# A change to a kernel

A Trainium2 kernel in Tile. Each change is traced through the code before it is run; then its result is given, and at the end why.

## The inputs

From the reference program:

~~~python
kernel_name = 'mk_prb_d1_jaxref_r4_e43d69'
_drawn_inputs = setup_inputs
def setup_inputs(seed: int=0):
    np.random.seed(seed)
    _w = jnp.asarray
    def _L0_attn_setup():
        import jax, jax.numpy as jnp
        import numpy as np
        import math
        D_MODEL = 256
        NUM_HEADS = 16
        D_HEAD = D_MODEL // NUM_HEADS
        N_FREQ = D_HEAD // 2 + 1
        COMPRESSION_RATIO = 0.5
        def _spectral_filter(t, mask):
            tf = jnp.fft.rfft(t, axis=-1)
            tf = tf * mask
            return jnp.fft.irfft(tf, n=t.shape[-1], axis=-1).astype(t.dtype)
        key = jax.random.key(seed)
        k_x, k_qkv, k_out, k_b, k_m = jax.random.split(key, 5)
        B, S = (2, 512)
        x = jax.random.normal(k_x, (B, S, D_MODEL), dtype=jnp.float32)
        w_qkv = jax.random.normal(k_qkv, (D_MODEL, 3 * D_MODEL), dtype=jnp.float32) / math.sqrt(D_MODEL)
        w_out = jax.random.normal(k_out, (D_MODEL, D_MODEL), dtype=jnp.float32) / math.sqrt(D_MODEL)
        b_out = jax.random.normal(k_b, (D_MODEL,), dtype=jnp.float32) * 0.01
        init_logit = math.log(COMPRESSION_RATIO / (1.0 - COMPRESSION_RATIO))
        mask_logits = init_logit + 0.1 * jax.random.normal(k_m, (N_FREQ,), dtype=jnp.float32)
        return {'x': x, 'w_qkv': w_qkv, 'w_out': w_out, 'b_out': b_out, 'mask_logits': mask_logits}
    _L0_attn_in = _L0_attn_setup()
    def _L0_ffn_setup():
        import jax, jax.numpy as jnp
        import numpy as np
        import math
        BETA = 0.9
        THRESHOLD = 1.0
        NUM_STEPS = 5
        ALPHA = 2.0
        @jax.custom_vjp
        def spike_fn(u):
            return (u > 0).astype(u.dtype)
        def _spike_fwd(u):
            return (spike_fn(u), u)
        def _spike_bwd(u, g):
            s = jnp.pi / 2.0 * ALPHA * u
            return (g * (ALPHA / 2.0) / (1.0 + s * s),)
        spike_fn.defvjp(_spike_fwd, _spike_bwd)
        key = jax.random.key(seed)
        k1, k2, k3 = jax.random.split(key, 3)
        n_embd = 256
        x = jax.random.normal(k1, (4, 512, n_embd), dtype=jnp.float32)
        W_fc = jax.random.normal(k2, (4 * n_embd, n_embd), dtype=jnp.float32) / math.sqrt(n_embd)
        W_proj = jax.random.normal(k3, (n_embd, 4 * n_embd), dtype=jnp.float32) / math.sqrt(4 * n_embd)
        return {'x': x, 'W_fc': W_fc, 'W_proj': W_proj}
    _L0_ffn_in = _L0_ffn_setup()
    _d = {'L0_attn_x': _L0_attn_in['x'], 'L0_attn_w_qkv': _L0_attn_in['w_qkv'], 'L0_attn_w_out': _L0_attn_in['w_out'], 'L0_attn_b_out': _L0_attn_in['b_out'], 'L0_attn_mask_logits': _L0_attn_in['mask_logits'], 'L0_ffn_W_fc': _L0_ffn_in['W_fc'], 'L0_ffn_W_proj': _L0_ffn_in['W_proj']}
    _x0 = _d['L0_attn_x']
    _d['L0_attn_x'] = jax.random.normal(jax.random.fold_in(jax.random.key(seed), 1), (2, 2048, 256), dtype=_x0.dtype)
    del _x0
    return _d
def setup_inputs(seed=0):
    import zlib
    import numpy as np
    out = dict(_drawn_inputs(seed))
    spreads = {}
    factors = {'L0_attn_b_out': 7.009, 'L0_attn_mask_logits': 35.705}
    for name, (base, spread) in spreads.items():
        noise = np.random.default_rng([zlib.crc32(name.encode()), seed]).standard_normal(out[name].shape)
        drawn = base * np.exp(spread * noise) if base else spread * noise
        out[name] = jnp.asarray(drawn.astype(out[name].dtype))
    for name, factor in factors.items():
        out[name] = (out[name] * factor).astype(out[name].dtype)
    return out
~~~

## The kernel

This version passes the check below.

~~~python
from contextlib import ExitStack
import concourse.bass as bass
import concourse.tile as tile
from concourse import mybir
from concourse.bass import ds
from concourse.masks import make_identity
from concourse._compat import with_exitstack
F32 = mybir.dt.float32
F32R = mybir.dt.float32r
BF16 = mybir.dt.bfloat16
I32 = mybir.dt.int32
AF = mybir.ActivationFunctionType
ALU = mybir.AluOpType
AX = mybir.AxisListType
PSUM = bass.MemoryType.PSUM
DRAM = bass.MemoryType.DRAM
P = 128
B, S, D = 2, 2048, 256
H, DH = 16, 16
FF = 4 * D
NBLK = B * S // 512
NFP = FF // 256
VW = H * 17 + 15
EPS = 1e-5
MSLACK = 0.505
MLIMIT_BITS = 0x42000000
@with_exitstack
def tile_spectral_attention_spiking_ffn(
    ctx: ExitStack,
    tc: tile.TileContext,
    x: bass.AP,
    wqk_t: bass.AP,
    wv: bass.AP,
    w_out: bass.AP,
    b_out: bass.AP,
    logits: bass.AP,
    wfc_t: bass.AP,
    wpr_t: bass.AP,
    dft: bass.AP,
    pick: bass.AP,
    blk: bass.AP,
    out: bass.AP,
):
    nc = tc.nc
    V, A, G, T, SP = nc.vector, nc.scalar, nc.gpsimd, nc.tensor, nc.sync
    ORDERED = {T.engine, A.engine, V.engine}
    def f(t):
        return t.bitcast(F32)
    const = ctx.enter_context(tc.tile_pool(name="const", bufs=1))
    dram = ctx.enter_context(tc.tile_pool(name="dram", bufs=1, space=DRAM))
    ps2 = ctx.enter_context(tc.tile_pool(name="ps2", bufs=3, space=PSUM))
    ps1 = ctx.enter_context(tc.tile_pool(name="ps1", bufs=1, space=PSUM))
    def psum2():
        return ps2.tile([P, 2, 512], F32, tag="ps2", name="ps2")
    def psum1(tag):
        return ps1.tile([P, 512], F32, tag=tag, name=tag)
    qkh = [dram.tile([4 * P, S], F32, tag=f"qkh{b}", name=f"qkh{b}") for b in range(B)]
    qkl = [dram.tile([4 * P, S], F32, tag=f"qkl{b}", name=f"qkl{b}") for b in range(B)]
    mhl = [dram.tile([H, 2, S], F32, tag=f"mhl{b}", name=f"mhl{b}") for b in range(B)]
    xtd = dram.tile([D, B * S], F32, tag="xtd", name="xtd")
    resd = dram.tile([B * S, D], F32, tag="resd", name="resd")
    atd = [[dram.tile([H, DH + 1, 1024], F32, tag=f"atd{b}{h}", name=f"atd{b}{h}") for h in range(2)]
           for b in range(B)]
    ident = const.tile([P, P], F32, tag="ident", name="ident")
    make_identity(nc, ident)
    vaug = [const.tile([P, S // P, VW], F32, tag=f"vaug{b}", name=f"vaug{b}") for b in range(B)]
    bias_o = const.tile([P, D], F32, tag="bias_o", name="bias_o")
    wo_h = const.tile([P, 2, D], F32R, tag="wo_h", name="wo_h")
    wo_l = const.tile([P, 2, D], F32R, tag="wo_l", name="wo_l")
    wfc_h = const.tile([P, 2, FF], F32R, tag="wfc_h", name="wfc_h")
    wfc_l = const.tile([P, 2, FF], F32R, tag="wfc_l", name="wfc_l")
    wpr_h = const.tile([P, 8, D], F32R, tag="wpr_h", name="wpr_h")
    wpr_l = const.tile([P, 8, D], F32R, tag="wpr_l", name="wpr_l")
    y0 = [const.tile([P, 512], F32, tag=f"y0{i}", name=f"y0{i}") for i in range(2)]
    qst = [const.tile([P, 1024], F32R, tag=f"qst{i}", name=f"qst{i}") for i in range(2)]
    kst = [const.tile([P, S], F32R, tag=f"kst{i}", name=f"kst{i}") for i in range(2)]
    wa = tc.alloc_tile_pool(name="wa", bufs=1)
    wk = tc.alloc_tile_pool(name="wk", bufs=2)
    def load_x(n):
        t = wk.tile([P, 4, D], F32, tag="x", name="x", bufs=3)
        SP.dma_start(t[:], x[n * 512:(n + 1) * 512, :].rearrange("(t p) d -> p t d", p=P))
        return t
    ordered = tc.manual_schedule(engines=ORDERED)
    ordered.__enter__()
    xs = {0: load_x(0)}
    lg = wa.tile([9, 1], F32, tag="lg", name="lg")
    A.dma_start(lg[:], logits[:])
    pk = wa.tile([9, P], F32, tag="pk", name="pk")
    A.dma_start(pk[:], pick[:])
    gd = wa.tile([P, P], F32, tag="gd", name="gd")
    A.dma_start(gd[:], dft[:])
    wraw = wk.tile([P, 4, D], F32, tag="h0", name="wraw")
    SP.dma_start(wraw[:], wqk_t.rearrange("(m p) d -> p m d", p=P))
    bkf = wa.tile([P, 32], F32, tag="bkf", name="bkf")
    A.dma_start(bkf[:], blk[:])
    A.activation(lg[:], lg[:], AF.Exp, scale=-1.0)
    V.tensor_scalar(lg[:], lg[:], 1.0, None, ALU.add)
    V.reciprocal(lg[:], lg[:])
    pm = psum1("acc")
    T.matmul(pm[:, 0:1], pk[:], lg[:], start=True, stop=True)
    mg = wa.tile([P, P], F32, tag="mg", name="mg")
    mk = wa.tile([P, 1], F32, tag="mk", name="mk")
    V.tensor_copy(mk[:], pm[:, 0:1])
    V.tensor_scalar(mg[:], gd[:], mk[:], None, ALU.mult)
    pm = psum1("misc")
    T.matmul(pm[:, :P], gd[:], mg[:], start=True, stop=True)
    cf = wa.tile([P, P], F32, tag="cf", name="cf")
    V.tensor_copy(cf[:], pm[:, :P])
    bk = wa.tile([P, 32], BF16, tag="bk", name="bk")
    V.tensor_copy(bk[:], bkf[:])
    wqk_h = wa.tile([P, 2, 512], F32R, tag="wqk_h", name="wqk_h")
    wqk_l = wa.tile([P, 2, 512], F32R, tag="wqk_l", name="wqk_l")
    pw = psum2()
    for c in range(2):
        for m in range(4):
            T.matmul(pw[:, c, m * P:(m + 1) * P], wraw[:, m, c * P:(c + 1) * P], cf[:],
                     start=(m == 0), stop=(m == 3), skip_group_check=True)
    A.copy(wqk_h[:], pw[:])
    V.tensor_tensor(wqk_l[:], pw[:], f(wqk_h[:]), ALU.subtract)
    def load_split(src, hi, lo):
        raw = wk.tile([P, 4, D], F32, tag="h0", name="wraw").rearrange("p a b -> p (a b)")
        raw = raw[:, :src.shape[1] * src.shape[2]].rearrange("p (a b) -> p a b", a=src.shape[1])
        SP.dma_start(raw, src)
        A.copy(hi, raw)
        G.tensor_tensor(lo, raw, f(hi), ALU.subtract)
    wv_h = wa.tile([P, 2, D], F32R, tag="wv_h", name="wv_h")
    wv_l = wa.tile([P, 2, D], F32R, tag="wv_l", name="wv_l")
    def layernorm(n):
        xt = xs.pop(n)
        st = wk.tile([P, 4, 6], F32, tag="st", name="st")
        mv = wk.tile([P, 4, 2], F32, tag="mv", name="mv")
        for t in range(4):
            V.bn_stats(st[:, t, :], xt[:, t, :])
            V.bn_aggr(mv[:, t, :], st[:, t, :])
        sm = wk.tile([P, 4, 4], F32, tag="sm", name="sm")
        var, rt, t1, nm = sm[:, 0, :], sm[:, 1, :], sm[:, 2, :], sm[:, 3, :]
        V.tensor_scalar(var, mv[:, :, 1], EPS, None, ALU.add)
        A.activation(rt, var, AF.Sqrt)
        V.tensor_scalar(nm, mv[:, :, 0], -1.0, None, ALU.mult)
        V.reciprocal(rt, rt)
        V.tensor_tensor(t1, rt, rt, ALU.mult)
        V.tensor_tensor(t1, t1, var, ALU.mult)
        V.tensor_scalar(t1, t1, -0.5, 1.5, ALU.mult, ALU.add)
        V.tensor_tensor(rt, rt, t1, ALU.mult)
        for t in range(4):
            (V if n == 0 else G).tensor_scalar(xt[:, t, :], xt[:, t, :], nm[:, t:t + 1], rt[:, t:t + 1],
                            ALU.add, ALU.mult)
        return xt
    def transpose_x(n, xt):
        pt = psum2()
        for c in range(2):
            for t in range(4):
                T.transpose(pt[:, c, t * P:(t + 1) * P], xt[:, t, c * P:(c + 1) * P], ident[:])
        xh = wk.tile([P, 2, 512], F32R, tag="xh", name="xh")
        xl = wk.tile([P, 2, 512], F32R, tag="xl", name="xl")
        A.copy(xh[:], pt[:])
        V.tensor_tensor(xl[:], pt[:], f(xh[:]), ALU.subtract)
        if n < NBLK - 1:
            xf = wk.tile([P, 2, 512], F32, tag="xf", name="xf", bufs=1)
            G.tensor_tensor(xf[:], f(xh[:]), f(xl[:]), ALU.add)
            SP.dma_start(xtd[:, n * 512:(n + 1) * 512].rearrange("(c p) t -> p c t", p=P), xf[:])
        return xh, xl
    nq = {}
    fm = wa.tile([64, B], F32, tag="fm", name="fm")
    def qk(n, xh, xl):
        b, blkn = n // 4, n % 4
        sq = wk.tile([P, 4, 512], BF16, tag="sq", name="sq", bufs=1)
        for o in range(2):
            pq = psum2()
            for i in range(2):
                m = 2 * o + i
                k = 0
                for c in range(2):
                    for w, r in ((wqk_h, xh), (wqk_l, xh), (wqk_h, xl)):
                        T.matmul(pq[:, i, :], w[:, c, m * P:(m + 1) * P], r[:, c, :],
                                 start=(k == 0), stop=(k == 5))
                        k += 1
            hi = wk.tile([P, 2, 512], F32R, tag="qh", name="qh", bufs=3)
            lo = wk.tile([P, 2, 512], F32R, tag="ql", name="ql", bufs=3)
            A.copy(hi[:], pq[:])
            A.activation(sq[:, 2 * o:2 * o + 2, :], pq[:], AF.Square)
            V.tensor_tensor(lo[:], pq[:], f(hi[:]), ALU.subtract)
            for dst, src in ((qkh[b], hi), (qkl[b], lo)):
                SP.dma_start(
                    dst[o * 256:(o + 1) * 256, blkn * 512:(blkn + 1) * 512].rearrange(
                        "(m p) t -> p m t", p=P), f(src[:]))
        return sq
    def norms(n, sq):
        b, blkn = n // 4, n % 4
        if blkn == 0:
            nq[b] = (wa.tile([64, 4, 512], F32, tag="nq", name="nq"),
                     wa.tile([P, 4], F32, tag=f"nm{b}", name="nm"))
        pn = psum1("acc")
        for m in range(4):
            T.matmul(pn[m * 32:(m + 1) * 32, :], bk[:], sq[:, m, :], start=True, stop=True)
        V.tensor_copy(nq[b][0][:, blkn, :], pn[0:64, :])
        V.tensor_reduce(nq[b][1][:, blkn:blkn + 1], pn[:], AX.X, ALU.max)
    def offsets(b):
        nqb, nmb = nq[b]
        top = wk.tile([P, 2], F32, tag="top", name="top")
        V.tensor_reduce(top[:, 0:1], nmb[:], AX.X, ALU.max)
        pk1 = psum1("acc")
        T.matmul(pk1[0:64, 0:1], ident[:, 64:128], top[:, 0:1], start=True, stop=True)
        V.tensor_copy(top[0:64, 1:2], pk1[0:64, 0:1])
        V.tensor_scalar(fm[:, b:b + 1], top[0:64, 0:1], top[0:64, 1:2], MSLACK, ALU.add, ALU.mult)
        m = nqb.rearrange("p a b -> p (a b)")
        for j in range(2):
            part = m[:, j * 1024:(j + 1) * 1024]
            G.tensor_scalar(part, part, top[0:64, 1:2], MSLACK, ALU.add, ALU.mult)
            hi = wk.tile([P, 2, 512], F32R, tag="qh", name="mh", bufs=3).rearrange("p a b -> p (a b)")
            lo = wk.tile([P, 2, 512], F32R, tag="ql", name="ml", bufs=3).rearrange("p a b -> p (a b)")
            G.tensor_scalar(hi[0:64], part, 1.0, 0.0, ALU.mult, ALU.add)
            G.tensor_tensor(lo[0:64], part, f(hi[0:64]), ALU.subtract)
            for o in range(2):
                for c, src in enumerate((hi, lo)):
                    SP.dma_start(mhl[b][o * 8:(o + 1) * 8, c, j * 1024:(j + 1) * 1024],
                                 f(src[o * 32:o * 32 + 8, :]))
    def vproj(n, xh, xl):
        b, blkn = n // 4, n % 4
        pv = psum2()
        for t in range(4):
            k = 0
            for c in range(2):
                for w, r in ((wv_h, xh), (wv_l, xh), (wv_h, xl)):
                    T.matmul(pv[:, t // 2, (t % 2) * D:(t % 2 + 1) * D],
                             r[:, c, t * P:(t + 1) * P], w[:, c, :],
                             start=(k == 0 and t % 2 == 0), stop=(k == 5 and t % 2 == 1),
                             skip_group_check=True)
                    k += 1
        va = vaug[b][:, blkn * 4:(blkn + 1) * 4, :H * 17].rearrange(
            "p t (h d) -> p t h d", d=17)[:, :, :, :DH]
        A.copy(va, pv.rearrange("p a (t h d) -> p (a t) h d", t=2, d=DH))
    def fc(xh, xl, fp):
        ph = psum2()
        for i in range(2):
            k = 0
            fo = (2 * fp + i) * P
            for c in range(2):
                for w, r in ((wfc_h, xh), (wfc_l, xh), (wfc_h, xl)):
                    T.matmul(ph[:, i, :], w[:, c, fo:fo + P], r[:, c, :],
                             start=(k == 0), stop=(k == 5))
                    k += 1
        h = wk.tile([P, 2, 512], F32, tag="h0", name="h")
        hh = wk.tile([P, 2, 512], F32R, tag="qh", name="hh", bufs=3)
        hl = wk.tile([P, 2, 512], F32R, tag="ql", name="hl", bufs=3)
        A.activation(h[:], ph[:], AF.Relu)
        V.tensor_tensor(h[:], h[:], h[:], ALU.mult)
        A.copy(hh[:], h[:])
        V.tensor_tensor(hl[:], h[:], f(hh[:]), ALU.subtract)
        return hh, hl
    def proj(yb, fp, hh, hl):
        for t in range(4):
            for i in range(2):
                fo = 2 * fp + i
                for k, (h, w) in enumerate(((hh, wpr_h), (hh, wpr_l), (hl, wpr_h))):
                    T.matmul(yb[t // 2][:, (t % 2) * D:(t % 2 + 1) * D],
                             h[:, i, t * P:(t + 1) * P], w[:, fo, :],
                             start=(fo == 0 and k == 0 and t % 2 == 0),
                             stop=(fo == 7 and k == 2 and t % 2 == 1),
                             skip_group_check=True)
    groups = [(b, hf, pr) for b in range(B) for hf in range(2) for pr in range(H // 2)]
    def load_offsets(gi):
        b, hf, pr = groups[gi]
        for i in range(2):
            SP.dma_start(f(qst[gi % 2][i * 64 + 48:i * 64 + 50, :]),
                         mhl[b][2 * pr + i, :, hf * 1024:(hf + 1) * 1024])
    def load_stacks(gi):
        b, hf, pr = groups[gi]
        q, k = f(qst[gi % 2][:]), f(kst[gi % 2][:])
        for i in range(2):
            r = (2 * pr + i) * DH
            for j, (qs, ks) in enumerate(((qkh[b], qkh[b]), (qkl[b], qkh[b]), (qkh[b], qkl[b]))):
                o = i * 64 + j * DH
                SP.dma_start(q[o:o + DH, :], qs[r:r + DH, hf * 1024:(hf + 1) * 1024])
                SP.dma_start(k[o:o + DH, :], ks[256 + r:256 + r + DH, :])
    xs[1] = load_x(1)
    xn = {0: layernorm(0)}
    load_split(wv.rearrange("(c p) n -> p c n", p=P), wv_h[:], wv_l[:])
    xs[2] = load_x(2)
    xn[1] = layernorm(1)
    for b in range(B):
        G.memset(vaug[b][:, :, H * 17:], 1.0)
        G.memset(vaug[b][:, :, :H * 17].rearrange("p t (h d) -> p t h d", d=17)[:, :, :, DH], 1.0)
    xt = transpose_x(0, xn.pop(0))
    vproj(0, *xt)
    for n in range(NBLK):
        xh, xl = xt
        if n + 2 < NBLK:
            xn[n + 2] = layernorm(n + 2)
        if n + 3 < NBLK:
            xs[n + 3] = load_x(n + 3)
        if n == NBLK - 2:
            A.preload_act_table(AF.Exp)
        sq = qk(n, xh, xl)
        if n + 1 < NBLK:
            xt = transpose_x(n + 1, xn.pop(n + 1))
        if n > 0:
            vproj(n, xh, xl)
        norms(n, sq)
        if n == 0:
            for i in range(2):
                G.memset(f(qst[i][:]), 0.0)
                G.memset(f(kst[i][:]), -1.0)
        if n in (1, 2):
            c = n - 1
            load_split(wfc_t[c * P:(c + 1) * P, :].rearrange("p (c f) -> p c f", c=1),
                       wfc_h[:, c:c + 1, :], wfc_l[:, c:c + 1, :])
        if n in (3, 4):
            c = n - 3
            load_split(wpr_t[c * 512:(c + 1) * 512, :].rearrange("(f p) d -> p f d", p=P),
                       wpr_h[:, 4 * c:4 * c + 4, :], wpr_l[:, 4 * c:4 * c + 4, :])
        if n == 5:
            load_split(w_out.rearrange("(c p) n -> p c n", p=P), wo_h[:], wo_l[:])
            SP.dma_start(bias_o[:], b_out.partition_broadcast(P))
        if n == 3:
            offsets(0)
            load_stacks(0)
            load_offsets(0)
    pend = [(0, *fc(*xt, 0))]
    offsets(1)
    pend.append((1, *fc(*xt, 1)))
    fx = wa.tile([64, 2], F32, tag="fx", name="fx")
    V.tensor_reduce(fx[:, 0:1], fm[:], AX.X, ALU.max)
    pf = psum1("misc")
    T.transpose(pf[0:1, 0:64], fx[:, 0:1], ident[0:64, 0:64])
    V.tensor_reduce(fx[0:1, 1:2], pf[0:1, 0:64], AX.X, ALU.max)
    pend.append((2, *fc(*xt, 2)))
    top = nc.values_load(fx[0:1, 1:2].bitcast(I32))
    yb = [psum1("acc"), psum1("misc")]
    proj(yb, *pend.pop(0))
    pend.append((3, *fc(*xt, 3)))
    while pend:
        proj(yb, *pend.pop(0))
    for i in range(2):
        V.tensor_copy(y0[i][:], yb[i][:])
    ordered.__exit__(None, None, None)
    wk.release()
    wa.release()
    with tc.If(top > MLIMIT_BITS):
        with tc.tile_pool(name="gp", bufs=1) as gp:
            q = gp.tile([P, S], F32R, tag="q", name="q")
            k = gp.tile([P, S], F32R, tag="k", name="k")
            mx = gp.tile([P, S // P, 2], F32, tag="mx", name="mx")
            mm = gp.tile([P, S // P], F32, tag="mm", name="mm")
            mmh = gp.tile([P, S // P], F32R, tag="mmh", name="mmh")
            mml = gp.tile([P, S // P], F32R, tag="mml", name="mml")
            V.memset(f(q[:]), 0.0)
            V.memset(f(k[:]), 0.0)
            for b in range(B):
                with tc.For_i(0, H, 1) as h:
                    for j, (qs, ks) in enumerate(((qkh, qkh), (qkl, qkh), (qkh, qkl))):
                        SP.dma_start(f(q[j * DH:(j + 1) * DH, :]), qs[b][ds(h * DH, DH), :])
                        SP.dma_start(f(k[j * DH:(j + 1) * DH, :]), ks[b][ds(h * DH + 256, DH), :])
                    for t in range(S // P):
                        for c in range(2):
                            pp = psum2()
                            for i in range(2):
                                kc = (2 * c + i) * 512
                                T.matmul(pp[:, i, :], q[:, t * P:(t + 1) * P], k[:, kc:kc + 512],
                                         start=True, stop=True)
                            V.tensor_reduce(mx[:, t, c:c + 1], pp[:], AX.XY, ALU.max)
                    V.tensor_reduce(mm[:], mx[:], AX.X, ALU.max)
                    V.tensor_copy(mmh[:], mm[:])
                    V.tensor_tensor(mml[:], mm[:], f(mmh[:]), ALU.subtract)
                    for c, src in enumerate((mmh, mml)):
                        with nc.allow_non_contiguous_dma(reason="row maxima"):
                            SP.dma_start(mhl[b][ds(h, 1), c, :].rearrange("o (t p) -> p (o t)", p=P),
                                         f(src[:]))
        load_offsets(0)
    wb = ctx.enter_context(tc.tile_pool(name="wb", bufs=2))
    ctx.enter_context(tc.manual_schedule(engines=ORDERED))
    prob, acc = {}, {}
    dve = []
    def scores(k, j):
        gi, c = divmod(k, S // P)
        sc = psum2()
        for i in range(2):
            r = slice(i * 64, (i + 1) * 64)
            T.matmul(sc[:, i, :], kst[gi % 2][r, c * P:(c + 1) * P],
                     qst[gi % 2][r, j * 512:(j + 1) * 512], start=True, stop=True)
        p = wb.tile([P, 2, 512], F32, tag="prob", name="prob", bufs=8)
        A.activation(p[:], sc[:], AF.Exp)
        prob[k, j] = p
    def values(k):
        gi, c = divmod(k, S // P)
        b, hf, pr = groups[gi]
        if c == 0:
            acc[gi] = psum1("acc")
        for j in range(2):
            p = prob.pop((k, j))
            for i in range(2):
                ct = 2 * j + i
                h = 2 * pr + i
                T.matmul(acc[gi][ct * 32:(ct + 1) * 32, :], vaug[b][:, c, h * 17:h * 17 + 32],
                         p[:, i, :], start=(c == 0), stop=(c == S // P - 1))
        if c == S // P - 1:
            o = wb.tile([P, 512], F32, tag="o", name="o")
            V.tensor_copy(o[:], acc.pop(gi)[:])
            for ct in range(4):
                j, i = divmod(ct, 2)
                SP.dma_start(atd[b][hf][2 * pr + i, :, j * 512:(j + 1) * 512],
                             o[ct * 32:ct * 32 + DH + 1, :])
            done.add(gi)
    done, stored = set(), set()
    def spikes(s, y):
        xx = wb.tile([P, 2, D], F32, tag="xx", name="xx")
        SP.dma_start(xx[:], x[s * 256:(s + 1) * 256, :].rearrange("(t p) d -> p t d", p=P))
        xv = xx.rearrange("p t d -> p (t d)")
        n = wb.tile([P, 512], F32, tag="n", name="n", bufs=1)
        st = {"mem": y}
        def first():
            V.tensor_scalar(n[:], y[:], 1.0, None, ALU.is_gt)
        def charge():
            st["u"] = wb.tile([P, 512], F32, tag="u", name="u", bufs=1)
            V.scalar_tensor_tensor(st["u"][:], st["mem"][:], 0.9, y[:], ALU.mult, ALU.add)
        def reset():
            nm = wb.tile([P, 512], F32, tag="mem", name="mem")
            V.scalar_tensor_tensor(nm[:], st["mem"][:], 1.0, st["u"][:], ALU.is_gt, ALU.subtract,
                                   reverse1=True)
            st["mem"] = nm
        def count():
            V.scalar_tensor_tensor(n[:], st["mem"][:], 1.0, n[:], ALU.is_gt, ALU.add)
        def last():
            V.scalar_tensor_tensor(xv, n[:], 0.2, xv, ALU.mult, ALU.add)
        def store():
            V.tensor_tensor(xx[:], xx[:], bias_o.unsqueeze(1).to_broadcast([P, 2, D]), ALU.add)
            SP.dma_start(resd[s * 256:(s + 1) * 256, :].rearrange("(t p) d -> p t d", p=P), xx[:])
            stored.add(s)
        return [first] + [charge, reset, count] * 4 + [last, store]
    def load_xt(s):
        t = wb.tile([P, 2, 256], F32, tag="xt", name="xt")
        SP.dma_start(t[:], xtd[:, s * 256:(s + 1) * 256].rearrange("(c p) t -> p c t", p=P))
        return t
    def split(t):
        xh = wb.tile([P, 2, 256], F32R, tag="xh", name="xh", bufs=1)
        xl = wb.tile([P, 2, 256], F32R, tag="xl", name="xl", bufs=1)
        G.tensor_scalar(xh[:], t[:], 1.0, 0.0, ALU.mult, ALU.add)
        G.tensor_tensor(xl[:], t[:], f(xh[:]), ALU.subtract)
        return xh, xl
    xtn = {}
    def feed_forward(s, nxt):
        if s not in xtn:
            xtn[s] = split(load_xt(s))
        xh, xl = xtn.pop(s)
        if nxt is not None:
            raw = load_xt(nxt)
        hs = []
        late = None
        for fp in range(NFP):
            ph = psum1("misc")
            for i in range(2):
                k = 0
                fo = (2 * fp + i) * P
                for c in range(2):
                    for w, r in ((wfc_h, xh), (wfc_l, xh), (wfc_h, xl)):
                        T.matmul(ph[:, i * 256:(i + 1) * 256], w[:, c, fo:fo + P], r[:, c, :],
                                 start=(k == 0 and i == 0), stop=(k == 5 and i == 1),
                                 skip_group_check=True)
                        k += 1
                    if c == 0 or i == 0:
                        yield 3, False
            h = wb.tile([P, 512], F32, tag="h", name="h")
            hh = wb.tile([P, 2, 256], F32R, tag=f"hh{fp}", name="hh", bufs=1)
            hl = wb.tile([P, 2, 256], F32R, tag=f"hl{fp}", name="hl", bufs=1)
            V.tensor_scalar(h[:], ph[:], 0.0, None, ALU.max)
            if late is not None:
                late()
            G.tensor_tensor(h[:], h[:], h[:], ALU.mult)
            G.tensor_scalar(hh.rearrange("p a b -> p (a b)"), h[:], 1.0, 0.0, ALU.mult, ALU.add)
            def late(h=h, hh=hh, hl=hl):
                V.tensor_tensor(hl.rearrange("p a b -> p (a b)"), h[:],
                                f(hh.rearrange("p a b -> p (a b)")), ALU.subtract)
            hs.append((hh, hl))
            yield 3, True
        if nxt is not None:
            xtn[nxt] = split(raw)
        yield from slot()
        yp = psum1("misc")
        for fo in range(8):
            hh, hl = hs[fo // 2]
            for t in range(2):
                for k, (h, w) in enumerate(((hh, wpr_h), (hh, wpr_l), (hl, wpr_h))):
                    T.matmul(yp[:, t * D:(t + 1) * D], h[:, fo % 2, t * P:(t + 1) * P], w[:, fo, :],
                             start=(fo == 0 and k == 0 and t == 0),
                             stop=(fo == 7 and k == 2 and t == 1), skip_group_check=True)
                if fo < 7 or t == 0:
                    yield 3, False
            if fo == 0:
                late()
        y = wb.tile([P, 512], F32, tag="y", name="y")
        V.tensor_copy(y[:], yp[:])
        dve.extend(spikes(s, y))
        yield 3, True
    def load_attention(b, hf, q):
        at = wb.tile([P, 2, 256], F32, tag="at", name="at")
        sm = wb.tile([P, 2, 256], F32, tag="sm", name="sm")
        rs = wb.tile([P, 2, D], F32, tag="rs", name="rs")
        tk = slice(q * 256, (q + 1) * 256)
        for c in range(2):
            src = atd[b][hf][c * 8:(c + 1) * 8, :, tk]
            SP.dma_start(at[:, c, :], src[:, 0:DH, :])
            SP.dma_start(sm[:, c, :], src[:, DH:DH + 1, :].to_broadcast([8, DH, 256]))
        row = b * S + hf * 1024 + q * 256
        SP.dma_start(rs[:], resd[row:row + 256, :].rearrange("(t p) d -> p t d", p=P))
        return at, sm, rs
    def normalize(at, sm):
        ah = wb.tile([P, 2, 256], F32R, tag="ah", name="ah", bufs=1)
        al = wb.tile([P, 2, 256], F32R, tag="al", name="al", bufs=1)
        return ah, al, [
            lambda: V.reciprocal(sm[:], sm[:]),
            lambda: V.tensor_tensor(at[:], at[:], sm[:], ALU.mult),
            lambda: V.tensor_copy(ah[:], at[:]),
            lambda: V.tensor_tensor(al[:], at[:], f(ah[:]), ALU.subtract),
        ]
    def out_proj(b, hf, q, ah, al, rs, po):
        for t in range(2):
            k = 0
            for c in range(2):
                for a, w in ((ah, wo_h), (ah, wo_l), (al, wo_h)):
                    T.matmul(po[:, t * D:(t + 1) * D], a[:, c, t * P:(t + 1) * P], w[:, c, :],
                             start=(k == 0 and t == 0), stop=(k == 5 and t == 1),
                             skip_group_check=True)
                    k += 1
                if t == 0 or c == 0:
                    yield 3, False
        rv = rs.rearrange("p t d -> p (t d)")
        V.tensor_tensor(rv, po, rv, ALU.add)
        row = b * S + hf * 1024 + q * 256
        SP.dma_start(out[row:row + 256, :].rearrange("(t p) d -> p t d", p=P), rs[:])
        yield 3, True
    outs = [(b, hf, q) for b in range(B) for hf in range(2) for q in range(4)]
    ready = []
    def prepare():
        b, hf, q = outs[0]
        if groups.index((b, hf, H // 2 - 1)) not in done or (b * 2 + hf) * 4 + q not in stored:
            return
        at, sm, rs = load_attention(*outs.pop(0))
        ah, al, ops = normalize(at, sm)
        dve[:0] = [lambda: None] * 3 + ops
        ready.append((b, hf, q, ah, al, rs))
    def slot():
        if ready:
            yield from out_proj(*ready.pop(0), psum1("misc")[:])
        if outs:
            prepare()
    def side():
        order = list(range(2 * NBLK - 2))
        for n, s in enumerate(order):
            yield from feed_forward(s, order[n + 1] if n + 1 < len(order) else None)
            yield from slot()
    LAG = 2
    NPAIR = len(groups) * (S // P)
    RATE = 3.0
    for i in range(2):
        dve.extend(spikes(2 * NBLK - 2 + i, y0[i]))
    stream = side()
    credit = 0.0
    for k in range(NPAIR + LAG):
        gi, c = divmod(k, S // P)
        if k < NPAIR:
            if c == 0 and gi + 1 < len(groups):
                load_stacks(gi + 1)
                load_offsets(gi + 1)
            for j in range(2):
                scores(k, j)
            credit += RATE
            while credit > 0 and stream is not None:
                step = next(stream, None)
                if step is None:
                    stream = None
                    break
                credit -= step[0]
                if step[1]:
                    break
        if k >= LAG:
            values(k - LAG)
        if dve:
            dve.pop(0)()
    while stream is not None and next(stream, None) is not None:
        pass
    while dve:
        dve.pop(0)()
    while outs or ready:
        if not ready:
            prepare()
            while dve:
                dve.pop(0)()
        for _ in out_proj(*ready.pop(0), psum2()[:, 0, :]):
            pass
def _constants():
    import numpy as np
    n = np.arange(DH)
    rows, freq = [], []
    for k in range(DH // 2 + 1):
        edge = k in (0, DH // 2)
        rows.append(np.cos(2 * np.pi * k * n / DH) * np.sqrt((1 if edge else 2) / DH))
        freq.append(k)
        if not edge:
            rows.append(np.sin(2 * np.pi * k * n / DH) * np.sqrt(2 / DH))
            freq.append(k)
    dft = np.kron(np.eye(P // DH), np.array(rows)).astype(np.float32)
    pick = np.zeros((DH // 2 + 1, P), np.float32)
    pick[np.tile(freq, P // DH), np.arange(P)] = 0.5
    blk = np.zeros((P, 32), np.float32)
    blk[np.arange(P), np.arange(P) // DH] = 1.0
    return dft, pick, blk
def kernel(L0_attn_x, L0_attn_w_qkv, L0_attn_w_out, L0_attn_b_out, L0_attn_mask_logits,
           L0_ffn_W_fc, L0_ffn_W_proj):
    import numpy as np
    import concourse.bacc as bacc
    from concourse.bass_utils import run_bass_kernel_spmd
    dft, pick, blk = _constants()
    c = np.ascontiguousarray
    wqkv = np.asarray(L0_attn_w_qkv)
    arrays = {
        "x": c(np.asarray(L0_attn_x).reshape(B * S, D)),
        "wqk_t": c(wqkv[:, :2 * D].T),
        "wv": c(wqkv[:, 2 * D:]),
        "w_out": c(np.asarray(L0_attn_w_out)),
        "b_out": c(np.asarray(L0_attn_b_out)),
        "logits": c(np.asarray(L0_attn_mask_logits).reshape(DH // 2 + 1, 1)),
        "wfc_t": c(np.asarray(L0_ffn_W_fc).T),
        "wpr_t": c(np.asarray(L0_ffn_W_proj).T),
        "dft": dft,
        "pick": pick,
        "blk": blk,
    }
    nc = bacc.Bacc("TRN2", target_bir_lowering=False, num_devices=1)
    args = [nc.dram_tensor(n, a.shape, F32, kind="ExternalInput").ap() for n, a in arrays.items()]
    args.append(nc.dram_tensor("out", (B * S, D), F32, kind="ExternalOutput").ap())
    with tile.TileContext(nc) as tc:
        tile_spectral_attention_spiking_ffn(tc, *args)
    r = run_bass_kernel_spmd(nc, [arrays], core_ids=[0])
    return r.results[0]["out"].reshape(B, S, D)
~~~

## The check

Each version is built for the chip and then run in the instruction-level simulator with its race detector on. The run must end, and the outputs must be finite and agree with the reference within bounds. A version can fail by a data race, a semaphore race, a deadlock, NaN or inf, wrong values, a read of memory that it has not written, or a refusal by the build. The simulator fills memory that was never written with NaN and refuses most reads of bytes that still belong to an earlier tile. Tile gives a tile its slot at its first write; tiles of one tag take their slots in the order in which the code first writes them, while other ready work may be reordered; a deadlock over slots is found when the kernel is built.

## Change 1, to the kernel above

~~~diff
--- before.py
+++ after.py
@@ -43,7 +43,7 @@
 ):
     nc = tc.nc
     V, A, G, T, SP = nc.vector, nc.scalar, nc.gpsimd, nc.tensor, nc.sync
-    ORDERED = {T.engine, A.engine, V.engine}
+    ORDERED = {T.engine, A.engine, V.engine, G.engine, SP.engine}
     def f(t):
         return t.bitcast(F32)
     const = ctx.enter_context(tc.tile_pool(name="const", bufs=1))
@@ -91,41 +91,13 @@
     A.dma_start(gd[:], dft[:])
     wraw = wk.tile([P, 4, D], F32, tag="h0", name="wraw")
     SP.dma_start(wraw[:], wqk_t.rearrange("(m p) d -> p m d", p=P))
+    wvr = wk.tile([P, 4, D], F32, tag="h0", name="wraw")
+    SP.dma_start(wvr[:, 0:2, :], wv.rearrange("(c p) n -> p c n", p=P))
+    xs[1] = load_x(1)
     bkf = wa.tile([P, 32], F32, tag="bkf", name="bkf")
-    A.dma_start(bkf[:], blk[:])
-    A.activation(lg[:], lg[:], AF.Exp, scale=-1.0)
-    V.tensor_scalar(lg[:], lg[:], 1.0, None, ALU.add)
-    V.reciprocal(lg[:], lg[:])
-    pm = psum1("acc")
-    T.matmul(pm[:, 0:1], pk[:], lg[:], start=True, stop=True)
-    mg = wa.tile([P, P], F32, tag="mg", name="mg")
-    mk = wa.tile([P, 1], F32, tag="mk", name="mk")
-    V.tensor_copy(mk[:], pm[:, 0:1])
-    V.tensor_scalar(mg[:], gd[:], mk[:], None, ALU.mult)
-    pm = psum1("misc")
-    T.matmul(pm[:, :P], gd[:], mg[:], start=True, stop=True)
-    cf = wa.tile([P, P], F32, tag="cf", name="cf")
-    V.tensor_copy(cf[:], pm[:, :P])
-    bk = wa.tile([P, 32], BF16, tag="bk", name="bk")
-    V.tensor_copy(bk[:], bkf[:])
-    wqk_h = wa.tile([P, 2, 512], F32R, tag="wqk_h", name="wqk_h")
-    wqk_l = wa.tile([P, 2, 512], F32R, tag="wqk_l", name="wqk_l")
-    pw = psum2()
-    for c in range(2):
-        for m in range(4):
-            T.matmul(pw[:, c, m * P:(m + 1) * P], wraw[:, m, c * P:(c + 1) * P], cf[:],
-                     start=(m == 0), stop=(m == 3), skip_group_check=True)
-    A.copy(wqk_h[:], pw[:])
-    V.tensor_tensor(wqk_l[:], pw[:], f(wqk_h[:]), ALU.subtract)
-    def load_split(src, hi, lo):
-        raw = wk.tile([P, 4, D], F32, tag="h0", name="wraw").rearrange("p a b -> p (a b)")
-        raw = raw[:, :src.shape[1] * src.shape[2]].rearrange("p (a b) -> p a b", a=src.shape[1])
-        SP.dma_start(raw, src)
-        A.copy(hi, raw)
-        G.tensor_tensor(lo, raw, f(hi), ALU.subtract)
-    wv_h = wa.tile([P, 2, D], F32R, tag="wv_h", name="wv_h")
-    wv_l = wa.tile([P, 2, D], F32R, tag="wv_l", name="wv_l")
-    def layernorm(n):
+    SP.dma_start(bkf[:], blk[:])
+    xs[2] = load_x(2)
+    def layernorm(n, eng):
         xt = xs.pop(n)
         st = wk.tile([P, 4, 6], F32, tag="st", name="st")
         mv = wk.tile([P, 4, 2], F32, tag="mv", name="mv")
@@ -143,9 +115,34 @@
         V.tensor_scalar(t1, t1, -0.5, 1.5, ALU.mult, ALU.add)
         V.tensor_tensor(rt, rt, t1, ALU.mult)
         for t in range(4):
-            (V if n == 0 else G).tensor_scalar(xt[:, t, :], xt[:, t, :], nm[:, t:t + 1], rt[:, t:t + 1],
-                            ALU.add, ALU.mult)
+            eng.tensor_scalar(xt[:, t, :], xt[:, t, :], nm[:, t:t + 1], rt[:, t:t + 1],
+                              ALU.add, ALU.mult)
         return xt
+    A.activation(lg[:], lg[:], AF.Exp, scale=-1.0)
+    V.tensor_scalar(lg[:], lg[:], 1.0, None, ALU.add)
+    V.reciprocal(lg[:], lg[:])
+    pm = psum1("acc")
+    T.matmul(pm[:, 0:1], pk[:], lg[:], start=True, stop=True)
+    mg = wa.tile([P, P], F32, tag="mg", name="mg")
+    mk = wa.tile([P, 1], F32, tag="mk", name="mk")
+    V.tensor_copy(mk[:], pm[:, 0:1])
+    V.tensor_scalar(mg[:], gd[:], mk[:], None, ALU.mult)
+    pm = psum1("misc")
+    T.matmul(pm[:, :P], gd[:], mg[:], start=True, stop=True)
+    xn = {0: layernorm(0, V)}
+    cf = wa.tile([P, P], F32, tag="cf", name="cf")
+    A.copy(cf[:], pm[:, :P])
+    def split_raw(raw, hi, lo):
+        A.copy(hi, raw)
+        G.tensor_tensor(lo, raw, f(hi), ALU.subtract)
+    def load_split(src, hi, lo):
+        raw = wk.tile([P, 4, D], F32, tag="h0", name="wraw").rearrange("p a b -> p (a b)")
+        raw = raw[:, :src.shape[1] * src.shape[2]].rearrange("p (a b) -> p a b", a=src.shape[1])
+        SP.dma_start(raw, src)
+        return lambda: split_raw(raw, hi, lo)
+    wv_h = wa.tile([P, 2, D], F32R, tag="wv_h", name="wv_h")
+    wv_l = wa.tile([P, 2, D], F32R, tag="wv_l", name="wv_l")
+    bk = wa.tile([P, 32], BF16, tag="bk", name="bk")
     def transpose_x(n, xt):
         pt = psum2()
         for c in range(2):
@@ -155,14 +152,14 @@
         xl = wk.tile([P, 2, 512], F32R, tag="xl", name="xl")
         A.copy(xh[:], pt[:])
         V.tensor_tensor(xl[:], pt[:], f(xh[:]), ALU.subtract)
-        if n < NBLK - 1:
-            xf = wk.tile([P, 2, 512], F32, tag="xf", name="xf", bufs=1)
-            G.tensor_tensor(xf[:], f(xh[:]), f(xl[:]), ALU.add)
-            SP.dma_start(xtd[:, n * 512:(n + 1) * 512].rearrange("(c p) t -> p c t", p=P), xf[:])
         return xh, xl
+    def store_x(n, xh, xl):
+        xf = wk.tile([P, 2, 512], F32, tag="xf", name="xf", bufs=1)
+        G.tensor_tensor(xf[:], f(xh[:]), f(xl[:]), ALU.add)
+        SP.dma_start(xtd[:, n * 512:(n + 1) * 512].rearrange("(c p) t -> p c t", p=P), xf[:])
     nq = {}
     fm = wa.tile([64, B], F32, tag="fm", name="fm")
-    def qk(n, xh, xl):
+    def qk(n, xh, xl, between):
         b, blkn = n // 4, n % 4
         sq = wk.tile([P, 4, 512], BF16, tag="sq", name="sq", bufs=1)
         for o in range(2):
@@ -184,6 +181,8 @@
                 SP.dma_start(
                     dst[o * 256:(o + 1) * 256, blkn * 512:(blkn + 1) * 512].rearrange(
                         "(m p) t -> p m t", p=P), f(src[:]))
+            if o == 0:
+                between()
         return sq
     def norms(n, sq):
         b, blkn = n // 4, n % 4
@@ -195,26 +194,27 @@
             T.matmul(pn[m * 32:(m + 1) * 32, :], bk[:], sq[:, m, :], start=True, stop=True)
         V.tensor_copy(nq[b][0][:, blkn, :], pn[0:64, :])
         V.tensor_reduce(nq[b][1][:, blkn:blkn + 1], pn[:], AX.X, ALU.max)
-    def offsets(b):
-        nqb, nmb = nq[b]
-        top = wk.tile([P, 2], F32, tag="top", name="top")
-        V.tensor_reduce(top[:, 0:1], nmb[:], AX.X, ALU.max)
+    tops = {}
+    def offsets_1(b):
+        tops[b] = wk.tile([P, 2], F32, tag="top", name="top")
+        V.tensor_reduce(tops[b][:, 0:1], nq[b][1][:], AX.X, ALU.max)
+    def offsets_2(b):
+        top = tops[b]
         pk1 = psum1("acc")
         T.matmul(pk1[0:64, 0:1], ident[:, 64:128], top[:, 0:1], start=True, stop=True)
         V.tensor_copy(top[0:64, 1:2], pk1[0:64, 0:1])
         V.tensor_scalar(fm[:, b:b + 1], top[0:64, 0:1], top[0:64, 1:2], MSLACK, ALU.add, ALU.mult)
-        m = nqb.rearrange("p a b -> p (a b)")
-        for j in range(2):
-            part = m[:, j * 1024:(j + 1) * 1024]
-            G.tensor_scalar(part, part, top[0:64, 1:2], MSLACK, ALU.add, ALU.mult)
-            hi = wk.tile([P, 2, 512], F32R, tag="qh", name="mh", bufs=3).rearrange("p a b -> p (a b)")
-            lo = wk.tile([P, 2, 512], F32R, tag="ql", name="ml", bufs=3).rearrange("p a b -> p (a b)")
-            G.tensor_scalar(hi[0:64], part, 1.0, 0.0, ALU.mult, ALU.add)
-            G.tensor_tensor(lo[0:64], part, f(hi[0:64]), ALU.subtract)
-            for o in range(2):
-                for c, src in enumerate((hi, lo)):
-                    SP.dma_start(mhl[b][o * 8:(o + 1) * 8, c, j * 1024:(j + 1) * 1024],
-                                 f(src[o * 32:o * 32 + 8, :]))
+    def offsets_3(b, j):
+        part = nq[b][0].rearrange("p a b -> p (a b)")[:, j * 1024:(j + 1) * 1024]
+        hi = wk.tile([P, 2, 512], F32R, tag="mh", name="mh", bufs=1).rearrange("p a b -> p (a b)")
+        lo = wk.tile([P, 2, 512], F32R, tag="ml", name="ml", bufs=1).rearrange("p a b -> p (a b)")
+        G.tensor_scalar(part, part, tops[b][0:64, 1:2], MSLACK, ALU.add, ALU.mult)
+        G.tensor_scalar(hi[0:64], part, 1.0, 0.0, ALU.mult, ALU.add)
+        G.tensor_tensor(lo[0:64], part, f(hi[0:64]), ALU.subtract)
+        for o in range(2):
+            for c, src in enumerate((hi, lo)):
+                SP.dma_start(mhl[b][o * 8:(o + 1) * 8, c, j * 1024:(j + 1) * 1024],
+                             f(src[o * 32:o * 32 + 8, :]))
     def vproj(n, xh, xl):
         b, blkn = n // 4, n % 4
         pv = psum2()
@@ -273,57 +273,78 @@
                 o = i * 64 + j * DH
                 SP.dma_start(q[o:o + DH, :], qs[r:r + DH, hf * 1024:(hf + 1) * 1024])
                 SP.dma_start(k[o:o + DH, :], ks[256 + r:256 + r + DH, :])
-    xs[1] = load_x(1)
-    xn = {0: layernorm(0)}
-    load_split(wv.rearrange("(c p) n -> p c n", p=P), wv_h[:], wv_l[:])
-    xs[2] = load_x(2)
-    xn[1] = layernorm(1)
+    xt = transpose_x(0, xn.pop(0))
+    wqk_h = wa.tile([P, 2, 512], F32R, tag="wqk_h", name="wqk_h")
+    wqk_l = wa.tile([P, 2, 512], F32R, tag="wqk_l", name="wqk_l")
+    pw = psum2()
+    for c in range(2):
+        for m in range(4):
+            T.matmul(pw[:, c, m * P:(m + 1) * P], wraw[:, m, c * P:(c + 1) * P], cf[:],
+                     start=(m == 0), stop=(m == 3), skip_group_check=True)
+    A.copy(wqk_h[:], pw[:])
+    V.tensor_tensor(wqk_l[:], pw[:], f(wqk_h[:]), ALU.subtract)
+    V.tensor_copy(bk[:], bkf[:])
+    split_raw(wvr[:, 0:2, :], wv_h[:], wv_l[:])
+    xn[1] = layernorm(1, G)
     for b in range(B):
         G.memset(vaug[b][:, :, H * 17:], 1.0)
         G.memset(vaug[b][:, :, :H * 17].rearrange("p t (h d) -> p t h d", d=17)[:, :, :, DH], 1.0)
-    xt = transpose_x(0, xn.pop(0))
-    vproj(0, *xt)
+    weights = {
+        0: [(wfc_t[c * P:(c + 1) * P, :].rearrange("p (c f) -> p c f", c=1),
+             wfc_h[:, c:c + 1, :], wfc_l[:, c:c + 1, :]) for c in range(2)],
+        2: [(wpr_t[c * 512:(c + 1) * 512, :].rearrange("(f p) d -> p f d", p=P),
+             wpr_h[:, 4 * c:4 * c + 4, :], wpr_l[:, 4 * c:4 * c + 4, :]) for c in range(2)],
+        4: [(w_out.rearrange("(c p) n -> p c n", p=P), wo_h[:], wo_l[:])],
+    }
+    later = []
     for n in range(NBLK):
         xh, xl = xt
-        if n + 2 < NBLK:
-            xn[n + 2] = layernorm(n + 2)
+        def between():
+            if n + 2 < NBLK:
+                xn[n + 2] = layernorm(n + 2, G)
+            if n + 2 == NBLK - 1:
+                A.preload_act_table(AF.Exp)
+        sq = qk(n, xh, xl, between)
         if n + 3 < NBLK:
             xs[n + 3] = load_x(n + 3)
-        if n == NBLK - 2:
-            A.preload_act_table(AF.Exp)
-        sq = qk(n, xh, xl)
+        if n < NBLK - 1:
+            store_x(n, xh, xl)
+        if n == 4:
+            offsets_2(0)
+        if n in (4, 5):
+            offsets_3(0, n - 4)
         if n + 1 < NBLK:
             xt = transpose_x(n + 1, xn.pop(n + 1))
-        if n > 0:
             vproj(n, xh, xl)
-        norms(n, sq)
+            norms(n, sq)
+        else:
+            norms(n, sq)
+            offsets_1(1)
+            vproj(n, xh, xl)
+        if n == 3:
+            offsets_1(0)
+        for step in later:
+            step()
+        later = [load_split(*w) for w in weights.get(n, ())]
         if n == 0:
             for i in range(2):
                 G.memset(f(qst[i][:]), 0.0)
                 G.memset(f(kst[i][:]), -1.0)
-        if n in (1, 2):
-            c = n - 1
-            load_split(wfc_t[c * P:(c + 1) * P, :].rearrange("p (c f) -> p c f", c=1),
-                       wfc_h[:, c:c + 1, :], wfc_l[:, c:c + 1, :])
-        if n in (3, 4):
-            c = n - 3
-            load_split(wpr_t[c * 512:(c + 1) * 512, :].rearrange("(f p) d -> p f d", p=P),
-                       wpr_h[:, 4 * c:4 * c + 4, :], wpr_l[:, 4 * c:4 * c + 4, :])
         if n == 5:
-            load_split(w_out.rearrange("(c p) n -> p c n", p=P), wo_h[:], wo_l[:])
             SP.dma_start(bias_o[:], b_out.partition_broadcast(P))
-        if n == 3:
-            offsets(0)
+        if n == 6:
             load_stacks(0)
             load_offsets(0)
-    pend = [(0, *fc(*xt, 0))]
-    offsets(1)
-    pend.append((1, *fc(*xt, 1)))
+    offsets_2(1)
     fx = wa.tile([64, 2], F32, tag="fx", name="fx")
     V.tensor_reduce(fx[:, 0:1], fm[:], AX.X, ALU.max)
+    pend = [(0, *fc(*xt, 0))]
+    offsets_3(1, 0)
+    offsets_3(1, 1)
     pf = psum1("misc")
     T.transpose(pf[0:1, 0:64], fx[:, 0:1], ident[0:64, 0:64])
     V.tensor_reduce(fx[0:1, 1:2], pf[0:1, 0:64], AX.X, ALU.max)
+    pend.append((1, *fc(*xt, 1)))
     pend.append((2, *fc(*xt, 2)))
     top = nc.values_load(fx[0:1, 1:2].bitcast(I32))
     yb = [psum1("acc"), psum1("misc")]
~~~

### Trace

1. The hunks, in order.
- `ORDERED` gains `G.engine` and `SP.engine`, so five engines follow code order in both manual schedules.
- Start-up: a second `h0` tile `wvr` is loaded by `SP`. `bkf` moves from `A` to `SP`. `load_x(1)` and `load_x(2)` come earlier. `layernorm` takes `eng`.
- The mask block moves below `layernorm`. `layernorm(0, V)` sits between the `misc` matmul and the copy to `cf`, which is now on `A`. `load_split` now returns its second half as a closure.
- `store_x` is taken out of `transpose_x`, and `qk` gets `between` after o = 0.
- `offsets` becomes `offsets_1`, `offsets_2` and `offsets_3(b, j)`. The last uses new tags `mh` and `ml`, bufs=1.
- The main loop is rearranged. `offsets_3(0, j)` runs at n = 4 and n = 5, `load_stacks(0)` at n = 6, weights at n = 0, 2, 4 with their splits one trip later.
- The tail calls `offsets_2(1)`, then `fc`, then `offsets_3(1, 0)` and `offsets_3(1, 1)`.

2. Start-up tiles. `h0` has two slots, taken by `wraw` and `wvr`. The first weight loads, at the end of n = 0, need both back. `wraw` is last read by the `pw` matmuls and `wvr` by `split_raw(wvr[:, 0:2, :], ...)`, both written before the loop. Shapes agree: `wvr[:, 0:2, :]` is [128, 2, 256], as is `wv_h`. `bkf` is written by `SP` before `V.tensor_copy(bk[:], bkf[:])`, and `bk` is first used by `norms(0)`. These close.

3. PSUM at the start. Does `pm` still name the `misc` tile when `cf` is copied? `layernorm` binds no outer `pm`, and `A.copy(cf[:], pm[:, :P])` is legal, since ScalarE reads PSUM. No other `misc` tile is written in between. Closed.

4. `x`, bufs=3: tiles 0, 1 and 2 come first. At n = 0 `load_x(3)` reuses x0, last read by `transpose_x(0)`, earlier in the code. At n = 1 `load_x(4)` reuses x1, whose transposes were written at n = 0. At n = 4 `load_x(7)` reuses x4, transposed at n = 3. `between` at n = 0 pops xs[2], at n = 1 xs[3], at n = 5 xs[7], all loaded. Its closure over `n` is called in the same trip.

5. `xh` and `xl`, bufs=2. At n, `transpose_x(n + 1)` takes the slot of n-1. The last readers of n-1 are `store_x(n-1)` and `vproj(n-1)`, both in trip n-1. Tile 7 survives to `fc`. `xf` has one slot, and its DMA follows its write directly. `sq` is read by `norms(n)` before `qk(n+1)` writes again. No cycle arises here.

6. Weight splits. n = 0 loads two `h0` tiles and n = 1 runs both closures; n = 2 loads two, n = 3 runs them; n = 4 loads one, n = 5 runs it. Each closure keeps its own `raw`, `hi` and `lo` from its `load_split` call. The `fc` tiles named `h` use the tag after all are released. Good.

7. Space, since 8192 bytes are added. Const is about 103808 bytes, `wa` about 22912. `wk` is x 12288, h0 8192, small statistics 448, xh and xl 16384, xf 4096, sq 4096, qh and ql 24576, mh and ml 8192: about 78272. The total is about 204992, against about 208 KiB usable (the Trainium skill's SBUF page). It fits.

8. The split `offsets` changes how long `nq[0][0]` lives. It is made in `norms` by `wa.tile([64, 4, 512], F32, tag="nq", name="nq")`, a tag without `b`, in a pool with `bufs=1`. Both batches share one slot, while `nm{b}` has one each. Does every access to batch 0's tile come before the first write of batch 1's?
- n = 0 to 3: `norms` writes columns 0 to 3 of batch 0's tile.
- n = 4, before `norms(4)`: `offsets_2(0)` and `offsets_3(0, 0)` touch columns 0 to 1023.
- n = 4, `norms(4)`: b = 1 and blkn = 0, so a new `nq` tile is asked for. Its first write is `V.tensor_copy(nq[b][0][:, blkn, :], pn[0:64, :])`.
- n = 5: `offsets_3(0, 1)` reads and writes `nq[0][0]` columns 1024 to 2047.
The answer is no: batch 0's tile has an accessor one trip after batch 1's first write. In the earlier version `offsets(0)` did both halves at n = 3.

9. Can the waits resolve by reordering? The release of batch 0's tile depends on all its accessors, including `G.tensor_scalar(part, part, tops[b][0:64, 1:2], ...)` with j = 1. The V copy in `norms(4)` needs that release for its slot. V is ordered, so all V work of n = 5 stays behind that copy, including the statistics of `layernorm(7)` and the `lo` subtractions of `qk(5)`. G is now ordered too: before the j = 1 instruction it must issue `layernorm(7, G)` in `between`, which needs V's `nm` and `rt` from n = 5. So V waits for G, and G waits for V. There is no second slot and no other route.

10. Could this instead show as a stale read? Slots go at first write and only after the earlier tile is released, so batch 1's data cannot overwrite batch 0's while an accessor is pending. The scheduler stops at the V copy instead.

11. Remaining places. `mh` and `ml` with one slot: the j = 1 write waits for the four DMAs of j = 0, already written in SP order. `tops` uses tag `top`, bufs=2, with two tiles. `load_stacks(0)` at n = 6 comes after the stores of batch 0 and after the `mhl[0]` DMAs. In the tail, `offsets_2(1)` writes `fm` column 1 before the reduce into `fx`. `A.preload_act_table(AF.Exp)` at n = 5 follows the last Sqrt, that of `layernorm(7)`. Nothing here fails earlier.

12. Weighing: one fault stands, certain on every schedule because the order of V and G is fixed. The single `nq` slot is wanted at `norms(4)` while `offsets_3(0, 1)` still holds it from behind. The forecast is a deadlock over slots, found while the kernel is built.

Verdict before the run: it deadlocks (chance of passing: 3 in 100).

### Result

The version deadlocked.

~~~text
DeadlockException: Deadlock detected!
Tile nq_825 (needed by I-832, InstTensorCopy from kernel.py::195) is waiting for a slot of tag 'nq' (without tag= or offset=, a tile's tag is its name) of pool 'wa' (bufs=1); all of that tag's slots are held by nq_328.
Tile ps2_926 (needed by I-927, InstMatmult from kernel.py::225) is waiting for a slot of tag 'ps2' (without tag= or offset=, a tile's tag is its name) of pool 'ps2' (bufs=3); all of that tag's slots are held by ps2_837, ps2_881, ps2_913.
If the tiles on a line above must be live at the same time, raise bufs= for their tag or give some of them another tag.
  line 652, in kernel: with tile.TileContext(nc) as tc:
~~~

## Trying a fix

Steps 8 and 9 found it: nq_825, wanted by I-832 in `norms(4)`, waits on nq_328, held for `offsets_3(0, 1)`; ps2_926 waits behind the stalled V. Both halves must precede `norms(4)`; a second 8192-byte slot would bring step 7's 204992 to 213184, past about 212,800.

~~~diff
--- before.py
+++ after.py
@@ -312,6 +312,6 @@
         if n == 4:
             offsets_2(0)
-        if n in (4, 5):
-            offsets_3(0, n - 4)
+            offsets_3(0, 0)
+            offsets_3(0, 1)
         if n + 1 < NBLK:
             xt = transpose_x(n + 1, xn.pop(n + 1))
~~~

Every accessor of batch 0's `nq` tile now precedes the first write of batch 1's, so the one slot is returned without needing later V or G work. The second half reuses `mh` and `ml` only after the first half's four DMAs, which stand earlier in SP order. Space is unchanged. The remaining risk is a hidden slot cycle in the second schedule, now ordered on G and SP too; its tile uses appear to close in code order. Chance of passing: 88 in 100.

The patched version passed the check.

The run confirms that the slot cycle is gone and that no second fault stopped the check; the patched version was not run on a chip. The patch cures the fault for the check. It gives up the spread of `offsets_3(0, j)` over n = 4 and n = 5. "Both halves must precede `norms(4)`" is stricter than the rule, even with one slot. Written straight after `norms(4)` in the same trip, the second half would stand behind no G or SP work that needs the stalled V copy, so by the code it could still release the tile; this is untried. Moving `mh` and `ml` back to `qh` and `ql` would make room for a second full-size slot, also untried.

## Why change 1 failed

Tile frees a slot only after all accessors of its tile, and code order on V and G lets no later work pass a stalled instruction. An accessor written after the next tile's first write can then be part of what that write waits for. Before the change, `offsets(0)` did both halves at n = 3, so the tile's last use was written before the next tile was asked for.

On a chip. The build stops while the instructions are being ordered, so no program exists and nothing reaches a chip.

The trace in hindsight. The forecast was right. Step 8 decided it, by finding one slot under a tag without `b`, and step 9 closed the cycle through `layernorm(7, G)`.

One detail of step 8 is wrong without changing its answer: `offsets_2(0)` touches no `nq` tile, and only `offsets_3(0, 0)` uses columns 0 to 1023. The slot turns of steps 4 to 6 hold, as does the sum in step 7. The result settles step 10: the build stopped on the slot, with no stale read. The pass of the patched version shows that the start-up, the `mh` and `ml` slots and the tail of steps 2 to 6 and 11 get through the check. The trace did not foresee the `ps2` line, a consequence of the same cycle.

To carry over. When a change defers part of a tile's use to a later loop trip, look up its tag and bufs and compare its last accessor with the first write of the next tile under that tag. If the engines in between are kept in code order, an accessor written after that write can close a cycle.
